# A change to a kernel

A Trainium2 kernel in raw Bass. Each change is traced through the code before it is run; then its result is given, and at the end why.

## The inputs

From the reference program:

~~~python
kernel_name = 'mk_cond_resid_d4_seqx_r2_8e0f27'
~~~

The reference program's inputs, by name, type and shape:

~~~text
x: float32 [4, 1024, 512]
cond_1024: float32 [4, 512]
L0_cond_Wx: float32 [512, 512]
L0_cond_Wh: float32 [512, 512]
L0_cond_b: float32 [512]
L1_cond_conv_b: float32 [512]
L1_cond_Wp: float32 [512, 128]
L1_cond_bp: float32 [128]
L1_cond_Ws: float32 [512, 64]
L1_cond_bs: float32 [64]
L1_cond_A_log: float32 [64]
L1_cond_dt_log: float32 [64]
L1_cond_Wo: float32 [64, 512]
L1_cond_bo: float32 [512]
L2_cond_Wx: float32 [512, 2048]
L2_cond_Wh: float32 [512, 2048]
L2_cond_b: float32 [2048]
L3_cond_base_layer: float32 [512, 512]
L3_cond_w1: float32 [512, 512]
L3_cond_b1: float32 [512]
L3_cond_w2: float32 [512, 8192]
L3_cond_b2: float32 [8192]
L3_cond_ln_g: float32 [512]
L3_cond_ln_b: float32 [512]
~~~

## The kernel

This version passes the check below. Parts that the changes do not touch are left out, as marked.

~~~python
import numpy as np
import concourse.bass as bass
from concourse import mybir
from contextlib import ExitStack
F32 = mybir.dt.float32
F16 = mybir.dt.float16
U32 = mybir.dt.uint32
ALU = mybir.AluOpType
ACT = mybir.ActivationFunctionType
AX = mybir.AxisListType
RMAX = bass.bass_isa.ReduceOp.max
P = 128
NB, T, D = 4, 1024, 512
CT = 32
NCH = T // CT
TOK = NB * CT
KB = D // P
QC = 32
NQ = P // QC
G = 4
GB = G * KB
NS = 64
TAPS = 4
RANK = 8
LN_EPS = 1e-5
H_SCALE = 4096.0
R_SCALE = 8192.0
NH = 2
HB = KB // NH
HG = G * HB
HW = HG * QC
RW = KB * QC
LO = 16
XS = 2 * LO
PIECES = [(a, a + 4) for a in range(0, CT, 4)]
W2C = 2048
W2G = 2 * D * RANK // W2C
W2N = W2G * KB
WQ = W2C // NQ
DP = WQ // RANK
W2BUFS = 3
VROWS = 56
XT_STEP = 4
HALO_STEP = 14
OUT_STEPS = [5, 11, 28, 29]
OUT_FREE_STEP = 8
SSM_MMS = [("u", TAPS - 1, b) for b in range(KB)] + [(c, k, b) for c in "BC" for k in range(TAPS) for b in range(KB)]
SSM_CUTS = [0, 9, 18, 27, 36]
EXP_STEP = 2
SERIES_STEP = 3
CT_STEP = 5
L0_STEPS = [6, 7, 8, 10]
X1_STEP = 6
WO_STEP = 9
X2_STEP = 10
HOLD_STEPS = [30, 31]
HS = CT * NB // 2
HT = HS // 2
LOG1P = (1.9999999998028126, 0.66666679307440023, 0.39998690902876916, 0.28620722106320493, 0.21393250697162652, 0.24413067815745709)
ARRIVE_STEP = 20
L2_STEP = 12
W1_STEP = 1
GELU_STEP = 2
W2_STEPS = [5 + -(-5 * q // 4) for q in range(W2N)]
LMAX_STEP = 5
LMAX_W = 1024
LMAX_N = KB * G * D // LMAX_W
LSCALE_STEP = LMAX_STEP + LMAX_N
LSPLIT_STEP = LSCALE_STEP + 3
H0_STEPS = [LSPLIT_STEP + G * (k + 1) for k in range(KB)]
WPK_STEP = 3
CB_STEP = 9
SSM_PREP_STEP = CT - 1
LAYER_STEP = CT
FIRST_HOLD = 6
def chunk_work(i):
    return dict(rnn=0 <= i < NCH, l0=i >= 0 and i + 1 < NCH, l0_after=i >= 0 and i + 2 < NCH, mid=1 <= i <= NCH,
                lstm=2 <= i <= NCH + 1, out=3 <= i <= NCH + 2)
FIRST_FULL, LAST_FULL = 4, NCH - 3
assert (LAST_FULL + 1 - FIRST_FULL) % 2 == 0
HEAD = list(range(0, FIRST_FULL))
TAIL = list(range(LAST_FULL + 1, NCH + 3))
def resid_stack_kernel(nc, x, cond, l0_Wx, l0_Wh, l0_b, conv_b, Wp, bp, Ws, bs, A_log, dt_log, Wo, bo,
                       l2_Wx, l2_Wh, l2_b, base, w1, b1, w2, b2, ln_g, ln_b, out):
    ctx = ExitStack()
    with ctx:
        def sb(name, shape, dt=F32):
            return ctx.enter_context(nc.sbuf_tensor(name, shape, dt))
        def pb(name):
            return ctx.enter_context(nc.psum_tensor(name, [P, 512], F32))
        def sem(name):
            return ctx.enter_context(nc.semaphore(name))
        stage = sb("stage", [P, 3 * 2048])
        def reuse(at):
            return stage[:, at * KB * TOK:(at + 1) * KB * TOK]
        whl = sb("lstm_Wh_parts", [P, KB, NH, 2, NQ, HW], F16)
        whr = sb("rnn_Wh_parts", [P, KB, 2, NQ, RW], F16)
        wxl = sb("lstm_Wx", [P, KB, G * D])
        wxr = sb("rnn_Wx", [P, KB, D])
        wp = sb("ssm_Wp", [P, KB, 2 * NS])
        ws = sb("ssm_Ws", [P, KB, NS])
        layer = sb("layer_plus_2I", [P, NB, KB, D])
# ... lines 103 to 115 left out
        xscale_r = sb("rnn_in_scale", [P, 1])
        b_lsc = sb("b_lstm_scaled", [P, NH, G, HB])
        spt = sb("softplus_A_dt", [P, 2])
        decay = sb("decay", [P, CT])
        decay1 = sb("decay1", [P, 1])
# ... lines 121 to 129 left out
        def hidden(v):
            return v.rearrange("p (b t n) -> p b t n", b=KB, t=CT)
        HALO = TAPS - 1
# ... lines 133 to 137 left out
        x2 = sb("x2", [P, KB, CT, NB])
        x2s = [sb("x2_scaled_0", [P, KB, CT, NB])[:, :, :, :], hidden(reuse(2))]
        xl = [sb(f"lstm_in_{e}", [P, CT, GB, NB]) for e in range(2)]
        hl = sb("lstm_h_scaled", [P, KB, CT, NB])
        x3s = [sb("x3_scaled_0", [P, KB, CT, NB])[:, :, :, :], hidden(reuse(5))]
        orow = sb("out_rows", [P, D])
        hrs = sb("rnn_h_parts", [P, KB, LO + NB], F16)
        hls = sb("lstm_h_parts", [P, KB, LO + NB], F16)
        tr_r = [sb(f"rnn_sums_{e}", [P, KB, XS + NB]) for e in range(2)]
        tr = [[sb(f"lstm_sums_{h}{e}", [P, HG, XS + NB]) for e in range(2)] for h in range(NH)]
        gate = [sb(f"lstm_gates_2c{h}", [P, G + 1, HB * NB]) for h in range(NH)]
        cell = [t[:, G, :] for t in gate]
        prod = [sb(f"lstm_ig_fc{h}", [P, 2, HB * NB]) for h in range(NH)]
        o_s = [sb(f"lstm_o_scaled{h}", [P, HB * NB]) for h in range(NH)]
        tc = [sb(f"lstm_tanh_c{h}", [P, HB * NB]) for h in range(NH)]
        zabs, zmax, ez, den, rden, sr, qr, bt, ct, drive, pol_a, pol_b, st_ = [
            stage[:, 3 * 512 + HS * q:3 * 512 + HS * (q + 1)] for q in range(13)]
        wpk = stage[:, 6 * 512:10 * 512].rearrange("p (k b c) -> p k b c", k=TAPS, b=KB)
        wo2 = stage[:, 10 * 512:11 * 512]
        y = stage[:, 11 * 512:11 * 512 + TOK].rearrange("p (t n) -> p t n", n=NB)
        states = st_.rearrange("p (t n) -> p t n", n=2)
        st0 = sb("state0", [P, 2])
        spw = sb("softplus_work", [P, 9, 2])
        whl32 = wxl
        xl_flat = [t[:, :, :, :].rearrange("p t g n -> p (t g n)") for t in xl]
        w1s = xl_flat[1].rearrange("p (k n) -> p k n", k=KB)
        w2s = [layer[:, q, :, :].rearrange("p k d -> p (k d)") for q in range(W2BUFS)]
        whr32 = layer[:, W2BUFS - 1, :, :]
        xw = xl_flat[0].rearrange("p (e r a d) -> p e r a d", e=2, r=RANK, d=DP)
        xab = sb("x_a", [RANK, NB, D])
        xbb = xl_flat[1][0:RANK, :].rearrange("p (n d) -> p n d", n=NB)
        baseI = layer[:, NB - 1, :, :]
        crow, lnc, lnq = [t[0:NB, :, :, :].rearrange("p b t n -> p (b t n)") for t in (x2, x2s[0], x3s[0])]
        stat = sb("ln_stat", [NB, 8])
        aeT = sb("aeT", [P, KB, QC])
        hmT = sb("hmT", [P, KB, QC])
        hm_arg = sb("hm_arg", [P, KB, QC])
        psL0, psL1, psR, psOut, psX, psS, psA, psB = [pb(n) for n in
            ("ps_lstm0", "ps_lstm1", "ps_rnn", "ps_out", "ps_x", "ps_ssm", "ps_lstm_in_a", "ps_lstm_in_b")]
        psL = (psL0, psL1)
        arg_r = psR[:, RW:RW + KB * NB].rearrange("p (g n) -> p g n", n=NB)
        arg = [psL0[:, HW + h * HG * NB:HW + (h + 1) * HG * NB].rearrange("p (g n) -> p g n", n=NB) for h in range(NH)]
        psI = (psA, psB)
        d_rnnw, d_rnnx, d_x0, d_rows, d_crow, d_lstmw, d_w1, d_wx, d_ssm, d_xab, d_base, d_b2 = [sem(n) for n in
            ("d_rnnw", "d_rnnx", "d_x0", "d_rows", "d_crow", "d_lstmw", "d_w1", "d_wx", "d_ssm", "d_xab", "d_base", "d_b2")]
        d_w2 = [sem(f"d_w2_{q}") for q in range(W2BUFS)]
        q_id, q_vec, q_cleared = [sem(n) for n in ("q_id", "vec_chain", "cleared")]
        (rows_mm, x0_mm, x0_t, xr0_mm, rmax, rmax_all, r_scaled, r_hi, r_split, rnn_h0_mm, ln_var, ln_std, ln_rows, ln_mm, ln_t,
         w1_mm, hm_t, hm_ready, w2_mm, xw_ready, lmax_s, lmax_all, l_scaled, l_src, l_hi, l_split, lstm_h0_mm, ab_exp,
# ... lines 187 to 192 left out
        x_arrived = sem("x_arrived")
        go = {e: sem(f"go_{e}") for e in ("pe", "act", "vec", "pool")}
        names = [f"{n}{h}" for h in range(NH) for n in ("lstm_mm", "lstm_summed", "lstm_gated", "lstm_cell", "lstm_tanhc",
                                                        "lstm_h_ready", "lstm_in_ready")]
        names += ["rnn_mm", "rnn_x_filled", "rnn_summed", "rnn_tanh", "rnn_h_hi", "rnn_h_ready", "vec_done", "pool_done", "act_done",
                  "xT_mm", "xT_ready", "l0_mm", "l0_ready", "b_mm", "c_mm", "exp_ready", "ct_ready", "y_ready", "wo_mm",
                  "x2_ready", "l2_mm", "l2_ready", "out_mm", "out_ready", "out_stored", "x1_ready", "x3_ready", "next_x_arrived"]
        sets = [{n: sem(f"{n}_{e}") for n in names} for e in range(2)]
# ... lines 201 to 206 left out
        def rows(w):
            return w.rearrange("(k p) n -> p k n", p=P)
        def pipeline(eng, body):
            for i in HEAD:
                body(i, i % 2, i, chunk_work(i), chunk_work(i - 1))
            with nc.Fori(FIRST_FULL, LAST_FULL, 2, engines=[eng.engine], hint_back_edge=True, head_slot={eng.engine: 0}) as i:
                for h in range(2):
                    body(i + h, (FIRST_FULL + h) % 2, None, chunk_work(FIRST_FULL + h), chunk_work(FIRST_FULL + 1))
            for i in TAIL:
                body(i, i % 2, i, chunk_work(i), chunk_work(i - 1))
        def next_chunk(eng, name):
            eng.wait_ge(go[name], 1)
            eng.sem_clear(go[name])
        @block.sync
        def _(sp):
            x_v = x.rearrange("n (i t) d -> i n t d", t=CT)
            out_v = out.rearrange("n (i t) d -> i n t d", t=CT)
            def load_w2(q):
                g, k = q // KB, q % KB
                sp.dma_start(w2s[q % W2BUFS], w2[P * k:P * (k + 1), W2C * g:W2C * (g + 1)]).then_inc(d_w2[q % W2BUFS], 16)
            sp.dma_start(xrow[:, :], x_v[0]).then_inc(d_x0, 16)
            sp.dma_start(whr32, rows(l0_Wh)).then_inc(d_rnnw, 16)
            sp.dma_start(wxr[:, :, :], rows(l0_Wx)).then_inc(d_rnnx, 16)
            sp.wait_ge(d_rows, 16 * 12)
            sp.dma_start(w1s, rows(w1)).then_inc(d_w1, 16)
            sp.dma_start(wp[:, :, :], rows(Wp)).then_inc(d_ssm, 16)
            sp.dma_start(ws[:, :, :], rows(Ws)).then_inc(d_ssm, 16)
            for h in range(2):
                sp.dma_start(wo2[NS * h:NS * (h + 1), :], Wo[:, :]).then_inc(d_ssm, 16)
            sp.dma_start(whl32[:, :, :], rows(l2_Wh)).then_inc(d_lstmw, 16)
            for q in range(W2BUFS - 1):
                load_w2(q)
            def body(i, par, known, w, p):
                S, S_last = sets[par], sets[1 - par]
                if known == 1:
                    sp.wait_ge(l_split, NH * KB * G)
                    sp.wait_ge(lstm_h0_mm, KB)
                    sp.dma_start(wxl[:, :, :], rows(l2_Wx)).then_inc(d_wx, 16)
                if w["l0_after"]:
                    sp.wait_ge(S["xT_mm"], 1)
                    sp.dma_start(xrow[:, :], x_v[i + 2]).then_inc(S["next_x_arrived"], 16)
                if known == 0:
                    sp.wait_ge(r_split, KB)
                    sp.wait_ge(rnn_h0_mm, 1)
                    for q in range(W2BUFS - 1, W2N):
                        if q >= W2BUFS:
                            sp.wait_ge(w2_mm, q - W2BUFS + 1)
                        load_w2(q)
                    sp.dma_start(baseI, rows(base)).then_inc(d_base, 16)
                    sp.wait_ge(w1_mm, 1)
                    for e, dst in ((0, xab[:, :, :]), (1, xbb)):
                        sp.wait_ge(xw_ready, W2G // 2 * (e + 1))
                        for q in range(NQ):
                            for n in range(NB):
                                sp.dma_start(dst[:, n, :].rearrange("r (a q d) -> r a q d", q=NQ, d=DP)[:, :, q, :],
                                             xw[QC * q + n:QC * q + n + 1, e, :, :, :]).then_inc(d_xab, 16)
                if p["out"]:
                    sp.wait_ge(S_last["out_stored"], 16 * NB)
                sp.wait_ge(arrive, 4)
                sp.sem_clear(set_range[1 - par])
                sp.sem_clear(arrive)
                for e in go.values():
                    sp.sem_inc(e, 1)
                if w["out"]:
                    sp.wait_ge(S["out_ready"], 1)
                    for n in range(NB):
                        sp.dma_start(out_v[i - 3, n], orow[CT * n:CT * (n + 1), :]).then_inc(S["out_stored"], 16)
            pipeline(sp, body)
            sp.wait_ge(sets[TAIL[-1] % 2]["out_stored"], 16 * NB)
        @block.gpsimd
        def _(pool):
            nc.gpsimd.memset(ident[:, :], 0.0).then_inc(q_id, 1)
            pool.wait_ge(q_id, 1)
            nc.gpsimd.affine_select(out=ident[:, :], in_=ident[:, :], compare_op=ALU.not_equal, fill=1.0, base=0,
                                    pattern=[[-1, P]], channel_multiplier=1).then_inc(q_id, 1)
            pool.wait_ge(q_id, 2)
            nc.gpsimd.memset(y, 0.0).then_inc(q_id, 1)
            pool.wait_ge(q_id, 3)
            pool.wait_ge(rmax, 1)
            nc.gpsimd.partition_all_reduce(wmaxa[:, 0:1], wmax[:, 0:1], P, RMAX).then_inc(rmax_all, 1)
            def body(_i, par, known, w, p):
                S, S_last = sets[par], sets[1 - par]
                n = [0]
                def step(ins):
                    n[0] += 1
                    ins.then_inc(S["pool_done"], 1)
                    pool.wait_ge(S["pool_done"], n[0])
                Q = nc.gpsimd
                def fill(s):
                    for h in range(NH):
                        if s >= 2:
                            pool.wait_ge(S[f"lstm_summed{h}"], s - 1)
                        elif p["lstm"]:
                            pool.wait_ge(S_last[f"lstm_summed{h}"], CT - 1 + s)
                        Q.tensor_copy(tr[h][s % 2][:, :, XS:XS + NB],
                                      xl[par][:, s, h * HG:(h + 1) * HG, :]).then_inc(S[f"lstm_in_ready{h}"], 1)
                def fill_rnn(s):
                    if s >= 2:
                        pool.wait_ge(S["rnn_summed"], s - 1)
                    else:
                        if p["rnn"]:
                            pool.wait_ge(S_last["rnn_summed"], CT - 1 + s)
                        if s == 0 and p["l0"]:
                            pool.wait_ge(S_last["l0_ready"], KB)
                        if s == 0 and known == 0:
                            pool.wait_ge(x0_t, 1 + KB)
                    Q.tensor_copy(tr_r[s % 2][:, :, XS:XS + NB], xr[par][:, :, s, :]).then_inc(S["rnn_x_filled"], 1)
                def x1_piece(a, z, par=par, S=S):
                    pool.wait_ge(S["rnn_tanh"], z)
                    Q.tensor_tensor(x1T[par][:, :, HALO + a:HALO + z, :], xT[par][:, :, a:z, :], hr[:, :, a:z, :], ALU.add
                                    ).then_inc(S["x1_ready"], 1)
                def x3_piece(a, z, par=par, S=S):
                    for h in range(NH):
                        pool.wait_ge(S[f"lstm_h_ready{h}"], z)
                    Q.tensor_tensor(x3s[par][:, :, a:z, :], x2s[par][:, :, a:z, :], hl[:, :, a:z, :], ALU.add
                                    ).then_inc(S["x3_ready"], 1)
                if w["lstm"]:
                    pool.wait_ge(S_last["l2_ready"], GB)
                if w["rnn"]:
                    fill_rnn(0)
# ... lines 327 to 334 left out
                for s in range(CT):
# ... lines 336 to 341 left out
                    if w["rnn"] and w["mid"] and s == HALO_STEP:
                        pool.wait_ge(S_last["x1_ready"], len(PIECES))
                        step(Q.tensor_copy(x1T[par][:, :, 0:HALO, :], x1T[1 - par][:, :, CT:CT + HALO, :]))
                    for a, z in PIECES:
                        if w["rnn"] and s == z:
                            if w["lstm"]:
                                pool.wait_ge(S["lstm_mm0"], s + 1)
                            x1_piece(a, z)
                        if w["lstm"] and s == z + 1:
                            pool.wait_ge(S["lstm_mm0"], s + 1)
                            x3_piece(a, z)
                next_chunk(pool, "pool")
            pipeline(pool, body)
        @block.scalar
        def _(act):
# ... lines 357 to 365 left out
            act.dma_start(vrow[52:56, :], row(ln_b, P)).then_inc(d_rows, 16)
            act.dma_start(nrow[0:2, :], row(bp, NS)).then_inc(d_rows, 16)
            act.dma_start(nrow[2:3, :], row(bs, NS)).then_inc(d_rows, 16)
            act.dma_start(nrow[3:4, :], row(A_log, NS)).then_inc(d_rows, 16)
            act.dma_start(nrow[4:5, :], row(dt_log, NS)).then_inc(d_rows, 16)
            act.dma_start(b2r[:, :], row(b2, WQ)).then_inc(d_b2, 16)
            act.wait_ge(ln_var, 1)
            nc.scalar.activation(stat[:, 3:4], stat[:, 2:3], ACT.Sqrt).then_inc(ln_std, 1)
            act.wait_ge(x0_mm, 1)
            nc.scalar.activation(xT[0].rearrange("p b t n -> p b n t"),
                                 psX[:, :].rearrange("p (b n t) -> p b n t", b=KB, n=NB), ACT.Identity).then_inc(x0_t, 1)
            act.dma_start(xrow[:, :], x.rearrange("n (i t) d -> i n t d", t=CT)[1]).then_inc(x_arrived, 16)
            nc.scalar.activation(stat[:, 6:7], stat[:, 2:3], ACT.Tanh).then_inc(ln_std, 1)
# ... lines 379 to 391 left out
            A = nc.scalar
            def body(_i, par, known, w, p):
                S, S_last = sets[par], sets[1 - par]
                def hidden_layer():
                    act.wait_ge(hm_t, 1)
                    for m in range(KB):
                        A.activation(hmT[:, m, 0:NB], hm_arg[:, m, 0:NB], ACT.Gelu, bias=b1T[:, m:m + 1]).then_inc(hm_ready, 1)
                def low_rank_rows(g):
                    act.wait_ge(w2_mm, KB * (g + 1))
                    A.activation(xw[:, g // (W2G // 2), :, g % (W2G // 2), :],
                                 (psB, psOut)[g % 2][:, 0:WQ].rearrange("p (d r) -> p r d", r=RANK), ACT.Copy).then_inc(xw_ready, 1)
                def lstm_weights(u):
                    k, g = u // G, u % G
                    src = whl32[:, k, g * D:(g + 1) * D]
                    if u == 0:
                        act.wait_ge(l_scaled, 1)
                    A.activation(src, src, ACT.Identity, scale=lgate[:, g // (G - 1):g // (G - 1) + 1]).then_inc(l_src, 1)
                    act.wait_ge(l_src, u + 1)
                    for h in range(NH):
                        A.activation(whl[:, k, h, 0, :, g * HB * QC:(g + 1) * HB * QC].rearrange("p j (b c) -> p j b c", b=HB),
                                     src.rearrange("p (h b j c) -> p h j b c", h=NH, b=HB, j=NQ)[:, h], ACT.Copy).then_inc(l_hi, 1)
                def gates(h, s):
                    act.wait_ge(S[f"lstm_summed{h}"], s + 1)
                    A.activation(gate[h][:, 0:G, :].rearrange("p g q -> p (g q)"), psL0[:, HW + h * HG * NB:HW + (h + 1) * HG * NB],
                                 ACT.Tanh, scale=gate_scale).then_inc(S[f"lstm_gated{h}"], 1)
                def out_gate(h, s):
                    act.wait_ge(S[f"lstm_gated{h}"], s + 1)
                    A.activation(o_s[h][:, :], gate[h][:, 2, :], ACT.Copy, scale=H_SCALE, bias=H_SCALE)
                def tanh_cell(h, s):
                    act.wait_ge(S[f"lstm_cell{h}"], s + 1)
                    A.activation(tc[h][:, :], cell[h], ACT.Tanh, scale=0.5).then_inc(S[f"lstm_tanhc{h}"], 1)
                for s in range(CT):
# ... lines 424 to 437 left out
                    if known == 0:
# ... lines 439 to 444 left out
                        if WPK_STEP <= s < WPK_STEP + TAPS * KB // 2:
                            if s == WPK_STEP:
                                act.wait_ge(d_ssm, 16 * 4)
                            for u in range(2 * (s - WPK_STEP), 2 * (s - WPK_STEP + 1)):
                                k, b = u // KB, u % KB
# ... lines 450 to 467 left out
                    if w["mid"]:
                        if s == EXP_STEP:
                            act.wait_ge(S["b_mm"], 1)
                            A.activation(zabs, psS[:, 0:HS], ACT.Abs, bias=b_BC[:, 0:1]).then_inc(S["act_done"], 1)
                            act.wait_ge(S["act_done"], 1)
                            A.activation(ez, zabs, ACT.Exp, scale=-1.0).then_inc(S["exp_ready"], 1)
                        if s == EXP_STEP + 1:
                            A.activation(zmax, psS[:, 0:HS], ACT.Relu, bias=b_BC[:, 0:1]).then_inc(S["exp_ready"], 1)
                        if s == CT_STEP:
                            act.wait_ge(S["c_mm"], 1)
                            A.activation(ct, psB[:, 0:HS], ACT.Tanh, bias=b_BC[:, 1:2]).then_inc(S["ct_ready"], 1)
                        if X2_STEP <= s < X2_STEP + 2:
                            act.wait_ge(S["wo_mm"], 1)
# ... lines 481 to 505 left out
        def _(vec):
            n = [0]
            def prep(ins, wait=True):
                n[0] += 1
                ins.then_inc(q_vec, 1)
                if wait:
                    vec.wait_ge(q_vec, n[0])
            V = nc.vector
            CLEAR = [hrs[:, :, :], hls[:, :, :], cell[0], cell[1], st0[:, :], x1T[0][:, :, :, :], psL0[:, :], psL1[:, :], psR[:, :],
# ... lines 515 to 528 left out
            def scales(e, hs):
                prep(V.tensor_scalar(wpow[:, e:e + 1], wmaxa[:, e:e + 1], 1e-18, None, ALU.max))
                prep(V.tensor_scalar(wpow[:, e:e + 1].bitcast(U32), wpow[:, e:e + 1].bitcast(U32), 0x7F800000, None, ALU.bitwise_and))
                prep(V.tensor_scalar(wscale[:, e:e + 1].bitcast(U32), wpow[:, e:e + 1].bitcast(U32), 0x7F800000, None, ALU.bitwise_xor))
                prep(V.tensor_scalar(wscale[:, e:e + 1], wscale[:, e:e + 1], 4096.0, None, ALU.mult), wait=False)
                prep(V.tensor_scalar(unscale[:, e:e + 1], wpow[:, e:e + 1], 0.5 / 4096.0 / hs, None, ALU.mult))
            vec.wait_ge(rows_mm, 3)
            prep(V.tensor_copy(vecT[:, :], psS[:, 0:VROWS]), wait=False)
            prep(V.tensor_copy(nvec[:, :], psS[:, VROWS:VROWS + 5]))
            vec.wait_ge(rmax_all, 1)
# ... lines 539 to 542 left out
            V.tensor_scalar(b_rsc[:, :], b_rnn, xscale_r[:, :], None, ALU.mult).then_inc(r_scaled, 1)
            prep(V.tensor_scalar(cond_l[:, :, 0:NB], condT, 2 * H_SCALE, None, ALU.mult), wait=False)
            vec.wait_ge(ln_std, 1)
            prep(V.reciprocal(stat[:, 5:6], stat[:, 3:4]))
# ... lines 547 to 559 left out
            def prepare(r):
# ... lines 561 to 578 left out
                if r == LSCALE_STEP + 2:
                    prep(V.tensor_scalar(lgate[:, 0:1], wscale[:, 1:2], 0.25, None, ALU.mult), wait=False)
                    V.tensor_scalar(lgate[:, 1:2], wscale[:, 1:2], 0.5, None, ALU.mult).then_inc(l_scaled, 1)
                    vec.wait_ge(l_scaled, 1)
                    prep(V.tensor_scalar(xscale[:, 1:2], wscale[:, 1:2], H_SCALE, None, ALU.mult), wait=False)
                    prep(V.tensor_scalar(xscale[:, 0:1], wscale[:, 1:2], 0.5 * H_SCALE, None, ALU.mult))
                    for g in range(G):
                        prep(V.tensor_scalar(b_lsc[:, :, g, :], b_lstm[:, g * KB:(g + 1) * KB].rearrange("p (h b) -> p h b", h=NH),
                                             xscale[:, g // (G - 1):g // (G - 1) + 1], None, ALU.mult), wait=(g == G - 1))
                if LSPLIT_STEP < r <= LSPLIT_STEP + KB * G:
# ... lines 589 to 591 left out
                    hi0, lo0, hi1, lo1 = [whl[:, k, h, e, :, g * HB * QC:(g + 1) * HB * QC].rearrange("p j (b c) -> p j b c", b=HB)
                                          for h in range(NH) for e in range(2)]
                    vec.wait_ge(l_hi, NH * u + 1)
                    V.tensor_tensor(lo0, s4[:, 0], hi0, ALU.subtract).then_inc(l_split, 1)
                    vec.wait_ge(l_hi, NH * u + 2)
                    V.tensor_tensor(lo1, s4[:, 1], hi1, ALU.subtract).then_inc(l_split, 1)
                if r == CB_STEP + 1:
                    vec.wait_ge(cb_mm, 1)
                    V.tensor_tensor(b_BC[:, :], nvec[:, 0:2], psL0[:, 0:2], ALU.add).then_inc(cb_ready, 1)
                if SSM_PREP_STEP <= r < SSM_PREP_STEP + 4:
                    a_exp, a_max, a_den, a_s, a_q, a_0, a_1 = [spw[:, q, :] for q in range(1, 8)]
                    if r == SSM_PREP_STEP:
                        vec.wait_ge(ab_exp, 2)
                        prep(V.tensor_scalar(a_max, ab, 0.0, None, ALU.max), wait=False)
                        prep(V.tensor_scalar(a_den, a_exp, 2.0, None, ALU.add))
                        prep(V.reciprocal(a_den, a_den))
# ... lines 608 to 617 left out
                    if r == SSM_PREP_STEP + 3:
                        prep(V.tensor_tensor(spt[:, :], a_1, a_max, ALU.add))
                        prep(V.tensor_tensor(decay1[:, :], spt[:, 0:1], spt[:, 1:2], ALU.mult))
                        prep(V.tensor_scalar(decay1[:, :], decay1[:, :], -1.0, 1.0, ALU.mult, ALU.add))
                        prep(V.memset(decay[:, :], 1.0))
                        V.tensor_scalar(decay[:, :], decay[:, :], decay1[:, :], None, ALU.mult).then_inc(ssm_consts, 1)
                if r == LAYER_STEP:
                    vec.wait_ge(d_base, 16)
                    vec.wait_ge(q_id, 2)
                    for b in range(KB):
                        d = baseI[:, b, P * b:P * (b + 1)]
                        prep(V.scalar_tensor_tensor(out=d, in0=ident[:, :], scalar=2.0, in1=d, op0=ALU.mult, op1=ALU.add), wait=(b == KB - 1))
                if r > LAYER_STEP and (r - LAYER_STEP) % 2 == 1:
                    u = (r - LAYER_STEP) // 2
                    vec.wait_ge(layer_mm, u + 1)
                    V.tensor_tensor(layer[:, u // KB, u % KB, :], psOut[:, :], baseI[:, u % KB, :], ALU.add
                                    ).then_inc(layer_ready, 1)
            def body(_i, par, known, w, p):
                S, S_last = sets[par], sets[1 - par]
                n = [0]
                def mark(ins):
                    n[0] += 1
                    ins.then_inc(S["vec_done"], 1)
                    return n[0]
                def half(t, h):
                    return t[:, h * HB:(h + 1) * HB]
                def transpose(h, s):
                    if known == 2 and s == 0:
                        vec.wait_ge(lstm_h0_mm, KB)
                    if s == 0:
                        vec.wait_ge(S[f"lstm_in_ready{h}"], 1)
                    vec.wait_ge(S[f"lstm_mm{h}"], s + 1)
                    return mark(V.transpose(tr[h][s % 2][:, :, 0:QC], psL[h][:, 0:HW].rearrange("p (g c) -> p g c", c=QC)))
                def reduce(h, s, at):
                    vec.wait_ge(S["vec_done"], at)
                    three = tr[h][s % 2][:, :, :].rearrange("p g (s n) -> p g s n", n=NB)[:, :, 0:XS // NB + 1:LO // NB, :]
                    V.tensor_reduce(arg[h], three.rearrange("p g s n -> p g n s"), AX.X, ALU.add
                                    ).then_inc(S[f"lstm_summed{h}"], 1)
                def products(h, s):
                    vec.wait_ge(S[f"lstm_gated{h}"], s + 1)
                    return mark(V.scalar_tensor_tensor(out=prod[h][:, :, :], in0=gate[h][:, 0:2, :], scalar=1.0,
                                                       in1=gate[h][:, G - 1:G + 1, :], op0=ALU.add, op1=ALU.mult))
                def new_cell(h, at):
                    vec.wait_ge(S["vec_done"], at)
                    V.scalar_tensor_tensor(out=cell[h], in0=prod[h][:, 1, :], scalar=0.5, in1=prod[h][:, 0, :],
                                           op0=ALU.mult, op1=ALU.add).then_inc(S[f"lstm_cell{h}"], 1)
                def next_x_filled(h, s):
                    if s + 1 < CT:
                        vec.wait_ge(S[f"lstm_in_ready{h}"], s + 2)
                def tanh_done(h, s):
                    vec.wait_ge(S[f"lstm_tanhc{h}"], s + 1)
                o3 = [t[:, :].rearrange("p (b n) -> p b n", b=HB) for t in o_s]
                t3 = [t[:, :].rearrange("p (b n) -> p b n", b=HB) for t in tc]
                def h_part(h, s):
                    return mark(V.tensor_tensor(half(hl, h)[:, :, s, :], o3[h], t3[h], ALU.mult))
                def hi_part(h):
                    return mark(V.tensor_tensor(half(hls, h)[:, :, 0:NB], o3[h], t3[h], ALU.mult))
                def lo_part(h, s, at):
                    vec.wait_ge(S["vec_done"], at)
                    V.tensor_tensor(half(hls, h)[:, :, LO:LO + NB], half(hl, h)[:, :, s, :], half(hls, h)[:, :, 0:NB], ALU.subtract
                                    ).then_inc(S[f"lstm_h_ready{h}"], 1)
                def ssm_stage(s, part):
# ... lines 680 to 685 left out
                    if s == SERIES_STEP + 1 and part == 0:
                        m_den[0] = mark(V.reciprocal(rden[:, HT:HS], den[:, HT:HS]))
                    if s == SERIES_STEP + 1 and part == 2:
                        vec.wait_ge(S["vec_done"], m_den[0])
# ... lines 690 to 700 left out
                    if s == SERIES_STEP + 3 and part == 2:
                        series(pol_a, pol_b, LOG1P[1], qr)
                        series(pol_b, pol_a, LOG1P[0], sr)
                    if s == SERIES_STEP + 4 and part == 0:
                        vec.wait_ge(S["exp_ready"], 2)
                        vec.wait_ge(S["vec_done"], m_p[0])
                        m_p[0] = mark(V.tensor_tensor(bt, pol_b, zmax, ALU.add))
                    if s == SERIES_STEP + 4 and part == 2:
                        vec.wait_ge(S["vec_done"], m_p[0])
                        at = mark(V.scalar_tensor_tensor(out=drive, in0=psS[:, HS:2 * HS], scalar=b_u, in1=bt, op0=ALU.add, op1=ALU.mult))
                        vec.wait_ge(S["vec_done"], at)
                        scan(0)
                    if s == SERIES_STEP + 5 and part == 0:
                        m_p[0] = scan(1)
                    if s == SERIES_STEP + 5 and part == 2:
                        vec.wait_ge(S["vec_done"], m_p[0])
                        vec.wait_ge(S["ct_ready"], 1)
                        mark(V.tensor_copy(st0[:, :], states[:, CT - 1, :]))
                        if known == 1:
                            vec.wait_ge(q_id, 3)
                        for h in range(2):
                            own = slice(NS * h, NS * (h + 1))
                            V.scalar_tensor_tensor(out=y[own, :, 2 * h:2 * h + 2], in0=states[own], scalar=spt[own, 1:2],
                                                   in1=ct.rearrange("p (t n) -> p t n", n=2)[own], op0=ALU.mult, op1=ALU.mult
                                                   ).then_inc(S["y_ready"], 1)
                def series(out_, in_, c, x_):
                    vec.wait_ge(S["vec_done"], m_p[0])
                    m_p[0] = mark(V.scalar_tensor_tensor(out=out_, in0=in_, scalar=c, in1=x_, op0=ALU.add, op1=ALU.mult))
                def scan(j):
                    dv = drive.rearrange("p (t n) -> p t n", n=2)
                    return mark(V.tensor_tensor_scan(states[:, :, j], decay[:, :], dv[:, :, j], st0[:, j:j + 1], ALU.mult, ALU.add))
                m_den, m_q, m_p = [0], [0], [0]
                def transpose_rnn(s):
                    if known == 0 and s == 0:
                        vec.wait_ge(rnn_h0_mm, 1)
                    vec.wait_ge(S["rnn_x_filled"], s + 1)
                    vec.wait_ge(S["rnn_mm"], s + 1)
                    return mark(V.transpose(tr_r[s % 2][:, :, 0:QC], psR[:, 0:RW].rearrange("p (g c) -> p g c", c=QC)))
                def reduce_rnn(s, at):
                    vec.wait_ge(S["vec_done"], at)
                    three = tr_r[s % 2][:, :, :].rearrange("p g (s n) -> p g s n", n=NB)[:, :, 0:XS // NB + 1:LO // NB, :]
                    V.tensor_reduce(arg_r, three.rearrange("p g s n -> p g n s"), AX.X, ALU.add).then_inc(S["rnn_summed"], 1)
                def rnn_hi(S_, s):
                    vec.wait_ge(S_["rnn_tanh"], s + 1)
                    V.tensor_scalar(hrs[:, :, 0:NB], hr[:, :, s, :], R_SCALE, None, ALU.mult).then_inc(S_["rnn_h_hi"], 1)
                def rnn_lo(S_, s):
                    vec.wait_ge(S_["rnn_h_hi"], s + 1)
                    V.scalar_tensor_tensor(out=hrs[:, :, LO:LO + NB], in0=hr[:, :, s, :], scalar=R_SCALE, in1=hrs[:, :, 0:NB],
                                           op0=ALU.mult, op1=ALU.subtract).then_inc(S_["rnn_h_ready"], 1)
                carried = w["rnn"] and p["lstm"]
                if carried:
                    rnn_hi(S_last, CT - 1)
                for s in range(CT):
                    if s == ARRIVE_STEP:
                        vec.sem_inc(arrive, 1)
                    if w["mid"] and not w["lstm"]:
                        ssm_stage(s, 0)
                    if w["lstm"]:
                        at = transpose(0, s)
                        if s == 0 and carried:
                            rnn_lo(S_last, CT - 1)
                        reduce(0, s, at)
                        at = transpose(1, s)
                        p_at = products(0, s)
                        reduce(1, s, at)
                        new_cell(0, p_at)
                        if w["rnn"]:
                            r_at = transpose_rnn(s)
                        p_at = products(1, s)
# ... lines 770 to 787 left out
                    if w["mid"]:
                        ssm_stage(s, 2)
                    if w["rnn"] and (s + 1 < CT or not w["lstm"]):
                        rnn_hi(S, s)
                        rnn_lo(S, s)
                    if known in (0, 1):
                        prepare(CT * known + s)
                next_chunk(vec, "vec")
            pipeline(vec, body)
        @block.tensor
        def _(pe):
            mm = nc.tensor.matmul
            def hold(n, bank=psS):
                for _ in range(n):
                    mm(bank[:, 3 * TOK:4 * TOK], ident[:, :], ident[:, :], start=True, stop=True)
            pe.wait_ge(q_id, 2)
            hold(FIRST_HOLD, psOut)
            pe.wait_ge(d_x0, 16)
# ... lines 806 to 808 left out
            pe.wait_ge(d_rows, 16 * 12)
            mm(psS[:, 0:VROWS], vrow[:, :], ident[0:VROWS, 0:VROWS], start=True, stop=True).then_inc(rows_mm, 1)
            for h in range(2):
                mm(psS[NS * h:NS * (h + 1), VROWS:VROWS + 5], nrow[:, :], ident[0:5, 0:5], start=True, stop=True,
                   tile_position=(0, NS * h)).then_inc(rows_mm, 1)
            hold(FIRST_HOLD, psOut)
            pe.wait_ge(x0_t, 1)
# ... lines 816 to 825 left out
            def light(r):
                s = r % CT
                if r < CT:
                    return (r > 0 and s not in (XT_STEP, CB_STEP) and r not in W2_STEPS and r not in H0_STEPS
                            and s not in L0_STEPS)
                return s == X2_STEP + 1
            def prepare(r):
# ... lines 833 to 859 left out
                if r == CB_STEP:
                    pe.wait_ge(d_ssm, 16 * 4)
                    for c in range(2):
                        for b in range(KB):
# ... lines 864 to 867 left out
                if r == LSCALE_STEP:
                    pe.wait_ge(lmax_s, 1)
                    mm(psL1[0:1, 0:P], wmax[:, 1:2], ident[:, :], start=True, stop=True).then_inc(lmax_row, 1)
                if r == LSCALE_STEP + 1:
                    pe.wait_ge(lmax_top, 1)
                    mm(psL1[:, P:P + 1], ident[0:1, 0:1].to_broadcast([1, P]), wmaxa[0:1, 1:2], start=True, stop=True).then_inc(lmax_all, 1)
                if r in H0_STEPS:
                    k = H0_STEPS.index(r)
# ... lines 876 to 885 left out
                if r >= LAYER_STEP and (r - LAYER_STEP) % 2 == 0:
# ... lines 887 to 892 left out
                    w_ = xab[:, u // KB, P * (u % KB):P * (u % KB + 1)]
                    mm(psOut[:, :], w_, xbb[:, u // KB, :], start=True, stop=True).then_inc(layer_mm, 1)
            def body(_i, par, known, w, p):
                S, S_last = sets[par], sets[1 - par]
                for s in range(CT):
# ... lines 898 to 903 left out
                        def products(h, k, parts=(0, 1)):
                            for e in parts:
                                for j in range(NQ):
                                    ins = mm(psL[h][QC * j:QC * j + LO + NB, 0:HW], hls[:, k, :], whl[:, k, h, e, j, :],
                                             start=(k == 0 and e == 0), stop=(k == KB - 1 and e == 1), tile_position=(0, QC * j))
                            return ins
# ... lines 910 to 970 left out
                    if w["mid"] and s < len(SSM_CUTS) - 1:
                        if s == 0:
                            pe.wait_ge(S_last["x1_ready"], len(PIECES))
                            if known == 1:
                                pe.wait_ge(wpk_ready, TAPS * KB)
                            if p["mid"]:
                                pe.wait_ge(S_last["l2_ready"], GB)
                        for q in range(SSM_CUTS[s], SSM_CUTS[s + 1]):
                            c, k, b = SSM_MMS[q]
                            w_ = dict(u=ws[:, b, :], B=wpk[:, k, b, 0:NS], C=wpk[:, k, b, NS:2 * NS])[c]
                            first, end = (b == 0, b == KB - 1) if c == "u" else (k == 0 and b == 0, k == TAPS - 1 and b == KB - 1)
                            for h in range(2):
                                o_ = dict(u=psS[NS * h:NS * (h + 1), HS:2 * HS], B=psS[NS * h:NS * (h + 1), 0:HS],
                                          C=psB[NS * h:NS * (h + 1), 0:HS])[c]
                                last = mm(o_.rearrange("p (t n) -> p t n", n=2), w_, x1T[1 - par][:, b, k:k + CT, 2 * h:2 * h + 2],
                                          start=first, stop=end, tile_position=(0, NS * h))
                            if end and c == "B":
                                last.then_inc(S["b_mm"], 1)
                            if end and c == "C":
                                last.then_inc(S["c_mm"], 1)
                    if w["l0"] and s in L0_STEPS:
# ... lines 992 to 994 left out
                        if m == 1 and w["mid"]:
                            pe.wait_ge(S["ct_ready"], 1)
                        if m >= 2:
                            pe.wait_ge(S["l0_ready"], m - 1)
                        for k in range(KB):
                            last = rnn_in(mm, wxr, xT[1 - par], (psA, psX if known == 0 else psB)[m % 2], m, k)
                        last.then_inc(S["l0_mm"], 1)
                    if w["mid"] and X1_STEP <= s < X1_STEP + KB:
                        b = s - X1_STEP
                        if b == 0 and w["l0"]:
                            pe.wait_ge(S["xT_ready"], 1)
                        mm(psX[:, TOK * b:TOK * (b + 1)], ident[:, :], x1T[1 - par][:, b, HALO:HALO + CT, :].rearrange("p t n -> p (t n)"),
                           start=(b == 0), stop=False)
                    if s in HOLD_STEPS and known != 1:
                        hold(3)
                    elif known in (0, 1) and light(CT * known + s):
                        hold(3)
                    if w["mid"] and s == WO_STEP:
                        pe.wait_ge(S["y_ready"], 2)
                        for b in range(KB):
                            last = mm(psX[:, TOK * b:TOK * (b + 1)], wo2[:, P * b:P * (b + 1)], y.rearrange("p t n -> p (t n)"),
                                      start=False, stop=(b == KB - 1))
                        last.then_inc(S["wo_mm"], 1)
                    if w["mid"] and L2_STEP <= s < L2_STEP + GB:
                        u = s - L2_STEP
                        g, b = u // KB, u % KB
                        if u == 0:
                            if known == 1:
                                pe.wait_ge(d_wx, 16)
                            pe.wait_ge(S["x2_ready"], KB)
                            if w["l0"]:
                                pe.wait_ge(S["l0_ready"], KB)
                        if u >= 2:
                            pe.wait_ge(S["l2_ready"], u - 1)
                        for k in range(KB):
                            w_ = wxl[:, k, g * D + P * b:g * D + P * (b + 1)]
                            last = mm(psI[b % 2][:, TOK * b:TOK * (b + 1)], w_, x2[:, k, :, :].rearrange("p t n -> p (t n)"),
                                      start=(k == 0), stop=(k == KB - 1))
                        last.then_inc(S["l2_mm"], 1)
                next_chunk(pe, "pe")
            pipeline(pe, body)
def x_transpose(mm, xrow, psX, ident, b):
    w_ = xrow[:, P * b:P * (b + 1)]
    return mm(psX[:, TOK * b:TOK * (b + 1)], w_, ident[:, :], start=True, stop=True)
def rnn_in(mm, wxr, xT, psI, m, k):
    w_ = wxr[:, k, P * m:P * (m + 1)]
    return mm(psI[:, TOK * m:TOK * (m + 1)], w_, xT[:, k, :, :].rearrange("p t n -> p (t n)"),
              start=(k == 0), stop=(k == KB - 1))
N_CLEAR = 13
_INS = ['x', 'cond_1024', 'L0_cond_Wx', 'L0_cond_Wh', 'L0_cond_b', 'L1_cond_conv_b', 'L1_cond_Wp', 'L1_cond_bp',
# ... lines 1045 to 1047 left out
def kernel(**inputs):
    import concourse.bacc as bacc
    from concourse.bass_utils import run_bass_kernel_spmd
    nc = bacc.Bacc("TRN2", target_bir_lowering=False, num_devices=1)
    arrays, args = {}, []
    for name in _INS:
        a = np.ascontiguousarray(inputs[name])
        arrays[f"in_{name}"] = a
        args.append(nc.dram_tensor(f"in_{name}", a.shape, mybir.dt.from_np(a.dtype), kind="ExternalInput").ap())
    out = nc.dram_tensor("out_0", (NB, T, D), F32, kind="ExternalOutput").ap()
# ... lines 1058 to 1061 left out
~~~

## The check

Each version is built for the chip and then run in the instruction-level simulator with its race detector on. The run must end, and the outputs must be finite and agree with the reference within bounds. A version can fail by a data race, a semaphore race, a deadlock, NaN or inf, wrong values, a read of memory that it has not written, or a refusal by the build. The simulator fills memory that was never written with NaN and refuses most reads of bytes that still belong to an earlier tile.

## Change 1, to the kernel above

~~~diff
--- before.py
+++ after.py
@@ -42,18 +42,18 @@
 VROWS = 56
 XT_STEP = 4
 HALO_STEP = 14
-OUT_STEPS = [5, 11, 28, 29]
+OUT_STEPS = [11, 28, 29, 30]
 OUT_FREE_STEP = 8
 SSM_MMS = [("u", TAPS - 1, b) for b in range(KB)] + [(c, k, b) for c in "BC" for k in range(TAPS) for b in range(KB)]
-SSM_CUTS = [0, 9, 18, 27, 36]
+SSM_CUTS = [0, 8, 16, 24, 32, 32, 36]
 EXP_STEP = 2
 SERIES_STEP = 3
-CT_STEP = 5
+CT_STEP = 6
 L0_STEPS = [6, 7, 8, 10]
 X1_STEP = 6
 WO_STEP = 9
 X2_STEP = 10
-HOLD_STEPS = [30, 31]
+HOLD_STEPS = [31]
 HS = CT * NB // 2
 HT = HS // 2
 LOG1P = (1.9999999998028126, 0.66666679307440023, 0.39998690902876916, 0.28620722106320493, 0.21393250697162652, 0.24413067815745709)
@@ -154,7 +154,7 @@
             stage[:, 3 * 512 + HS * q:3 * 512 + HS * (q + 1)] for q in range(13)]
         wpk = stage[:, 6 * 512:10 * 512].rearrange("p (k b c) -> p k b c", k=TAPS, b=KB)
         wo2 = stage[:, 10 * 512:11 * 512]
-        y = stage[:, 11 * 512:11 * 512 + TOK].rearrange("p (t n) -> p t n", n=NB)
+        y = stage[:, 11 * 512:11 * 512 + HS]
         states = st_.rearrange("p (t n) -> p t n", n=2)
         st0 = sb("state0", [P, 2])
         spw = sb("softplus_work", [P, 9, 2])
@@ -280,8 +280,6 @@
             nc.gpsimd.affine_select(out=ident[:, :], in_=ident[:, :], compare_op=ALU.not_equal, fill=1.0, base=0,
                                     pattern=[[-1, P]], channel_multiplier=1).then_inc(q_id, 1)
             pool.wait_ge(q_id, 2)
-            nc.gpsimd.memset(y, 0.0).then_inc(q_id, 1)
-            pool.wait_ge(q_id, 3)
             pool.wait_ge(rmax, 1)
             nc.gpsimd.partition_all_reduce(wmaxa[:, 0:1], wmax[:, 0:1], P, RMAX).then_inc(rmax_all, 1)
             def body(_i, par, known, w, p):
@@ -644,8 +642,6 @@
                 def transpose(h, s):
                     if known == 2 and s == 0:
                         vec.wait_ge(lstm_h0_mm, KB)
-                    if s == 0:
-                        vec.wait_ge(S[f"lstm_in_ready{h}"], 1)
                     vec.wait_ge(S[f"lstm_mm{h}"], s + 1)
                     return mark(V.transpose(tr[h][s % 2][:, :, 0:QC], psL[h][:, 0:HW].rearrange("p (g c) -> p g c", c=QC)))
                 def reduce(h, s, at):
@@ -716,13 +712,8 @@
                         vec.wait_ge(S["vec_done"], m_p[0])
                         vec.wait_ge(S["ct_ready"], 1)
                         mark(V.tensor_copy(st0[:, :], states[:, CT - 1, :]))
-                        if known == 1:
-                            vec.wait_ge(q_id, 3)
-                        for h in range(2):
-                            own = slice(NS * h, NS * (h + 1))
-                            V.scalar_tensor_tensor(out=y[own, :, 2 * h:2 * h + 2], in0=states[own], scalar=spt[own, 1:2],
-                                                   in1=ct.rearrange("p (t n) -> p t n", n=2)[own], op0=ALU.mult, op1=ALU.mult
-                                                   ).then_inc(S["y_ready"], 1)
+                        V.scalar_tensor_tensor(out=y, in0=st_, scalar=spt[:, 1:2], in1=ct, op0=ALU.mult, op1=ALU.mult
+                                               ).then_inc(S["y_ready"], 1)
                 def series(out_, in_, c, x_):
                     vec.wait_ge(S["vec_done"], m_p[0])
                     m_p[0] = mark(V.scalar_tensor_tensor(out=out_, in0=in_, scalar=c, in1=x_, op0=ALU.add, op1=ALU.mult))
@@ -748,6 +739,9 @@
                     V.scalar_tensor_tensor(out=hrs[:, :, LO:LO + NB], in0=hr[:, :, s, :], scalar=R_SCALE, in1=hrs[:, :, 0:NB],
                                            op0=ALU.mult, op1=ALU.subtract).then_inc(S_["rnn_h_ready"], 1)
                 carried = w["rnn"] and p["lstm"]
+                if w["lstm"]:
+                    for h in range(NH):
+                        vec.wait_ge(S[f"lstm_in_ready{h}"], 1)
                 if carried:
                     rnn_hi(S_last, CT - 1)
                 for s in range(CT):
@@ -1010,10 +1004,14 @@
                     elif known in (0, 1) and light(CT * known + s):
                         hold(3)
                     if w["mid"] and s == WO_STEP:
-                        pe.wait_ge(S["y_ready"], 2)
+                        pe.wait_ge(S["y_ready"], 1)
                         for b in range(KB):
-                            last = mm(psX[:, TOK * b:TOK * (b + 1)], wo2[:, P * b:P * (b + 1)], y.rearrange("p t n -> p (t n)"),
-                                      start=False, stop=(b == KB - 1))
+                            o_ = psX[:, TOK * b:TOK * (b + 1)].rearrange("p (t n) -> p t n", n=NB)
+                            for h in range(2):
+                                own = slice(NS * h, NS * (h + 1))
+                                last = mm(o_[:, :, 2 * h:2 * h + 2], wo2[own, P * b:P * (b + 1)],
+                                          y[own].rearrange("p (t n) -> p t n", n=2),
+                                          start=False, stop=(b == KB - 1), tile_position=(NS * h, 0))
                         last.then_inc(S["wo_mm"], 1)
                     if w["mid"] and L2_STEP <= s < L2_STEP + GB:
                         u = s - L2_STEP
~~~

### Trace

1. The diff, in order.
 - `OUT_STEPS` becomes 11, 28, 29, 30: the output matmuls into psOut.
 - `SSM_CUTS` becomes 0, 8, 16, 24, 32, 32, 36: the u, B and C matmuls in psS and psB.
 - `CT_STEP` goes from 5 to 6: the ACT read of psB into `ct`.
 - `HOLD_STEPS` loses 30: the dummy matmuls on psS.
 - `y` becomes [128, 64] at stage column 5632.
 - The Pool memset of `y` and the third `q_id` increment go.
 - The wait on `lstm_in_ready{h}` moves from `transpose` to the head of the Vector body.
 - The two half-partition writes of `y`, with the wait `q_id` 3, become one write, one `y_ready`.
 - The PE waits `y_ready` 1 and issues eight row-split matmuls into psX.

2. OUT_STEPS. The PE and evacuation lines using these indices are left out. What shows is that stores wait for `S["out_ready"]` and the next chunk waits for `S_last["out_stored"]`. The printed `light` function does not refer to OUT_STEPS. The x3 buffer being read has the opposite parity to the one that Pool's loop over `PIECES` writes in the chunk. In the next chunk its x3 writes wait for `S["lstm_mm0"]`, a later PE increment; the Trainium skill's tensor-engine text says matmuls complete in program order. No printed line turns the move into a fault.

3. SSM_CUTS. `SSM_MMS` has 4 u, 16 B and 16 C entries, 36 in all. Steps 0 to 3 take eight each, step 4 none, step 5 takes 32 to 35. B ends at index 19 in step 2, so `b_mm` still comes in step 2, where `EXP_STEP` waits for it. C starts at index 20 in step 2 and ends at 35 in step 5, so `c_mm` comes in step 5. Every entry is issued once.

4. Does anything write psB between the parts of C? The l0 matmuls begin at step 6 with m=0 in psA. The m=1 group in psB at step 7 first executes `pe.wait_ge(S["ct_ready"], 1)` when mid is on. The l2 group uses psB from step 13, after WO_STEP 9, whose `y_ready` follows `ct_ready`. The bank's accumulation and its ACT read are therefore separated from later writers.

5. Is CT_STEP 6 a cycle? ACT at step 6 needs `c_mm` from PE step 5. PE step 7 needs `ct_ready` from ACT step 6. Vector needs it at SERIES_STEP+5 = 8, part 2, and PE needs `y_ready` at 9. Each wait points back to an earlier step, so no circle appears in these lines.

6. HOLD_STEPS. `hold` writes psS columns 384 to 511 with start=True, clearing bits in the whole bank. At step 31 the u and B sums, finished at step 2, need no more accumulation. Dropping the hold at 30 removes writes only and takes away no semaphore increment.

7. New `y`: 64 columns from 5632 end at 5696, within 6144. `st_` starts at 1536 + 768 = 2304, so there is no overlap. Batch pair h lives on partitions 64h to 64h+63, as the psS and psB destinations show. The flat product `st_ * spt * ct` gives the same elements as the two old halves. All 128 partitions are written before `y_ready` 1, so the removed zero fill has no remaining reader: each new matmul reads `y[own]`, not cross-half columns.

8. The product's inputs: `scan(0)` and `scan(1)` are covered by `vec.wait_ge(S["vec_done"], m_p[0])`, and `ct` by `ct_ready`. Both tensor inputs and the scalar start at partition 0 in SBUF. For the next chunk's overwrite of `y`, PE has waited for `x2_ready`, which ACT raises behind its wait on `wo_mm`, before it can reach its next-chunk handshake. One increment meets the new wait of 1.

9. `q_id` now reaches 2. Printed waits on Vector and PE ask for 2, and both printed waits for 3 are removed. Left-out lines cannot be searched for another.

10. Does the moved `lstm_in_ready` wait deadlock? Vector now stops before carried `rnn_hi(S_last, CT - 1)`. Pool's `fill(0)` depends on `S_last["lstm_summed..."]` reaching 31 and its printed entry wait is `S_last["l2_ready"]`; `fill_rnn(0)` asks for previous-chunk sums and l0. Those come from the preceding chunk. The exact Pool calls are partly left out, but the printed helpers need nothing that the delayed `rnn_hi` produces. The reduce at s=0 still follows both fills, and the transpose columns 0:32 do not meet the fill's 32:36.

11. The wo matmuls. For b=0, h=0: weights `wo2[0:64, 0:128]`, data `y[0:64]` as [64, 32, 2], destination psX columns 0,1,4,5,... on all 128 partitions, `tile_position=(0, 0)`. For h=1: rows 64:128, columns 2,3,6,7,..., `tile_position=(64, 0)`. Both halves of `wo2` were loaded with Wo under `d_ssm`. The products and columns are right. The x1 matmuls had cleared psX's bits at b=0 and written all four column blocks, so each wo matmul adds once.

12. Are the h=0 and h=1 writes ordered in the bank? They use disjoint row tiles, rows 0–63 and 64–127, issued back to back with no semaphore. Both write psX over all four quadrants, 64 fp32 columns each. The PSUM text of the Trainium skill says different row tiles cannot access one PSUM bank at the same time and that software must order them. It reports a collision error at four or more columns. Disjoint columns do not help, since the hazard is by bank and quadrant.

13. Does PE program order close step 12? The tensor-engine text says tiles in distinct row groups run concurrently, with starts about 4 ns apart, though they end in issue order. Completion order does not separate their writes. The old code used all 128 rows per wo matmul. The printed split matmuls elsewhere vary only the column tile, `(0, NS * h)` or `(0, QC * j)`, thus different quadrants. This pair is the new case, and it repeats for b=0..3, seven adjacent row-tile changes per chunk.

14. The changed steps, flat `y`, moved wait and counts hold in the printed lines. An open place is psX: row tiles (0,0) and (64,0) write the same bank with nothing between them. It arises first in the first mid chunk at step 9. The values would be right if the writes were serialised. The forecast is a PSUM bank conflict between the unsynchronised row tiles.

Verdict before the run: it fails with a data race (chance of passing: 42 in 100).

### Result

The version failed with a data race.

~~~text
PsumBankConflict: PSUM bank conflict (core 0): PE WRITE(ps_x) and the earlier PE WRITE(ps_x) both use PSUM bank 4, partitions 0-31, and nothing orders them: the earlier instruction is PE instruction #1667 and engine PE is only synchronized with PE instructions through #1627. PSUM collision: two Tensor Engine matmuls from different row tiles (stationary operands at SBUF partitions 0 and 64, tiling mode 64x128) write the same PSUM bank quadrant (partitions 0-127 and 0-127) without ordering. The PE array runs different row tiles of one tiling mode concurrently; on trn2 this is NRT error 1004 (PSUM_COLLISION) at 4 or more fp32 columns per matmul and silently wrong sums at 1-2 columns.
Prior Instruction I-18409 :  PE Matmult wait:S[y_ready_1]>=1 out=[dt.float32@ps_x_set:[[512, 128], [4, 32], [1, 2]]] in=[dt.float32@stage_set+5632:[[6144, 64], [1, 64]], dt.float32@stage_set+5120:[[6144, 64], [1, 128]]] start_tensor_calc=False stop_tensor_calc=False tile_size=(64, 128) tile_position=(0, 0) 
Current Instruction I-18410 :  PE Matmult out=[dt.float32@ps_x_set+2:[[512, 128], [4, 32], [1, 2]]] in=[dt.float32@stage_set+398848:[[6144, 64], [1, 64]], dt.float32@stage_set+398336:[[6144, 64], [1, 128]]] start_tensor_calc=False stop_tensor_calc=False tile_size=(64, 128) tile_position=(64, 0) 
~~~

## Trying a fix

Step 12 found it: I-18409 is the wo matmul b=0, h=0 at tile (0, 0), I-18410 its h=1 partner at (64, 0), eight bytes further into ps_x. PE has waited on nothing between them. One completion wait between all h=0 and all h=1 matmuls supplies the order.

~~~diff
--- before.py
+++ after.py
@@ -1006,11 +1006,14 @@
                     if w["mid"] and s == WO_STEP:
                         pe.wait_ge(S["y_ready"], 1)
-                        for b in range(KB):
-                            o_ = psX[:, TOK * b:TOK * (b + 1)].rearrange("p (t n) -> p t n", n=NB)
-                            for h in range(2):
-                                own = slice(NS * h, NS * (h + 1))
+                        for h in range(2):
+                            own = slice(NS * h, NS * (h + 1))
+                            for b in range(KB):
+                                o_ = psX[:, TOK * b:TOK * (b + 1)].rearrange("p (t n) -> p t n", n=NB)
                                 last = mm(o_[:, :, 2 * h:2 * h + 2], wo2[own, P * b:P * (b + 1)],
                                           y[own].rearrange("p (t n) -> p t n", n=2),
-                                          start=False, stop=(b == KB - 1), tile_position=(NS * h, 0))
+                                          start=False, stop=(h == 1 and b == KB - 1), tile_position=(NS * h, 0))
+                            if h == 0:
+                                last.then_inc(S["y_ready"], 1)
+                                pe.wait_ge(S["y_ready"], 2)
                         last.then_inc(S["wo_mm"], 1)
                     if w["mid"] and L2_STEP <= s < L2_STEP + GB:
~~~

Vector brings `y_ready` to 1 and PE, after its h=0 group completes, to 2, so the h=1 group starts behind every h=0 write. One row-tile change per chunk remains, and it waits. `wo_mm` still counts 1 for its readers, and `stop` falls only on the final matmul. The open risks are a left-out user of `y_ready` and a fault at the moved steps that this one hid, mainly around OUT_STEPS; both look small. Chance of passing: 83 in 100.

The patched version passed the check.

The pass confirms that one completion wait between the h=0 and the h=1 matmuls, with `stop` only on the final matmul, is enough for the check; the patched version was not run on a chip. The patch cures the fault: the increment sits on the last h=0 matmul, and PE matmuls complete in program order. It gives up the overlap of the two row tiles. That no left-out line uses `y_ready` stays unread. No other printed place needs mending.

## Why change 1 failed

The deciding rule, from the message and the Trainium skill's PSUM page, is that different row tiles of one tiling mode may not write one bank quadrant at once, whatever their columns. Before the change, each wo matmul used all 128 rows, with zeros in `y`, so there was no second row tile. A run on the chip would be affected too: the PSUM page reports error 1004 at four or more columns, and each matmul here writes 64. This kernel was not run on one.

The trace in hindsight. The forecast was right. Step 12 decided it by asking whether the two row tiles share a bank, and step 13 refused program order as the answer. Recounted, these hold: 64 columns each, eight matmuls with seven row-tile changes, `y` ending at 5696, C starting at index 20. Step 2 leaned on left-out PE lines; its x3 parity agrees with the printed `out_v[i - 3]`, `chunk_work` and `x3s[par]`, but the matmul that reads the buffer is not shown. Step 10 rested partly on left-out Pool calls. The patched version keeps every part of the change except the order of the wo matmuls, their `stop` flags and the added increment and wait, and passes, which settles those doubts for the simulator only.

To carry over. When a full-height matmul is split by rows of the stationary operand, check whether the pieces write the same PSUM bank and quadrants; disjoint columns and PE issue order do not separate different row tiles of one tiling mode.
